# A change to a kernel

A Trainium2 kernel in raw Bass. Each change is traced through the code before it is run; then its result is given, and at the end why.

## The inputs

From the reference program:

~~~python
kernel_name = 'mk_audio_tower_d1_tok_audfeat512_r4_549df8'
~~~

The reference program's inputs, by name, type and shape:

~~~text
x: float32 [32, 1024, 48]
L0_tok_chan_w: float32 [64, 8]
L0_tok_chan_b: float32 [64, 8]
L0_tok_conv_w: float32 [128, 512, 8]
L0_tok_marker: float32 [128]
L0_attn_qkv_w: float32 [384, 128]
L0_attn_qkv_b: float32 [384]
L0_attn_out_w: float32 [128, 128]
L0_attn_out_b: float32 [128]
L0_ffn_Wg: float32 [128, 8]
L0_ffn_bg: float32 [8]
L0_ffn_W1: float32 [8, 128, 128]
L0_ffn_b1: float32 [8, 128]
L0_ffn_W2: float32 [8, 128, 128]
L0_ffn_b2: float32 [8, 128]
~~~

## The kernel

This version passes the check below. Parts that the changes do not touch are left out, as marked.

~~~python
from contextlib import ExitStack
import numpy as np
import concourse.bass as bass
from concourse import mybir
ALU = mybir.AluOpType
ACT = mybir.ActivationFunctionType
F32 = mybir.dt.float32
F32R = mybir.dt.float32r
I32 = mybir.dt.int32
AX = mybir.AxisListType
P = 128
BATCH, T_RAW, CHANS = 32, 1024, 48
PATCH, PER_CHAN, MAX_CHANS = 8, 8, 64
TOKENS = T_RAW // PATCH
HID = 128
HEADS, HD = 8, 16
EXPERTS = 8
KCH = PATCH * CHANS // P
GB = 4
GROUPS = BATCH // GB
GT = GB * TOKENS
TILES = BATCH + 1
MT = BATCH
# ... lines 24 to 29 stand in the diff
    for name, n in (("wg", EXPERTS), ("pe", HID), ("cos", TOKENS), ("sin", TOKENS), ("ident", P), ("headmask", HEADS),
                    ("headrows", P), ("rank", EXPERTS), ("cw", KCH * PER_CHAN), ("cb", KCH * PER_CHAN),
                    ("marker", HID), ("bias", 5), ("ob", HID), ("bg", EXPERTS),
                    ("b1", EXPERTS), ("parity", 2), ("low_key", 1), ("hide_high", 1),
                    ("row_parity", 2), ("low_row", 1)):
        COLS[name] = (at, n)
        at += n
    return at
NCOLS = _columns()
def audio_tower_kernel(nc, xt, convw, consts, wqkv, wo, w1, w2, b2bd, out):
    parts_dram = nc.dram_tensor("parts_dram", [GROUPS, 2, HEADS, 2, HD, GT], F32).ap()
    km_dram = nc.dram_tensor("km_dram", [HEADS, HD], F32).ap()
    ctx = ExitStack()
    with ctx:
        def sb(name, shape, dt=F32):
            return ctx.enter_context(nc.sbuf_tensor(name, shape, dt))
        def sem(name):
            return ctx.enter_context(nc.semaphore(name))
        cst = sb("cst", [P, NCOLS])
        def const(name):
            at, n = COLS[name]
            return cst[:, at:at + n]
# ... lines 52 to 55 left out
        pe_bias = sb("pe_bias", [P, HID])
        x_sb = sb("x_sb", [P, XSLOTS, KCH, GT])
        h = sb("h", [P, TILES, HID])
        stats = sb("stats", [P, TILES, 6])
# ... lines 60 to 63 left out
        wo_sb = sb("wo_sb", [P, HID])
        ident_r = sb("ident_r", [P, P], F32R)
        ones_head = sb("ones_head", [P, 2, 32])
        xn = sb("xn", [P, 2, GB, HID])
        xnT = sb("xnT", [P, 2, GT])
        xnT_m = sb("xnT_m", [P, 1])
        rope_a = sb("rope_a", [P, 2, GB, TOKENS])
        rope_b = sb("rope_b", [P, 2, GB, TOKENS])
        q32 = sb("q32", [P, GB, TOKENS])
        k_all = sb("k_all", [P, BATCH, TOKENS])
        v_all = sb("v_all", [P, BATCH, HID])
# ... lines 75 to 79 left out
        negmax = sb("negmax", [P, 2, HEADS])
        negm = [sb(f"negm{s}", [P, P], F32R) for s in range(2)]
        probs = sb("probs", [P, 2, HEADS, TOKENS])
# ... lines 83 to 88 stand in the diff
        qm = sb("qm", [P, 2])
        km_pad = sb("km_pad", [P, P])
        km_rows = sb("km_rows", [P, HEADS // 2])
# ... lines 92 to 94 left out
        qm_shift = sb("qm_shift", [P, 2 * 120 + HEADS])
        vm_heads, bv_wide = cbw[:, 0, :], cbw[:, 1, :]
        qm_tiled = cbw[:, 2, :].rearrange("p (a h) -> p a h", h=HEADS)
        vm_row = sb("vm_row", [1, HID])
# ... lines 99 to 101 left out
        mq = sb("mq", [P, 2, 4])
        attT_m = sb("attT_m", [P, BATCH])
        conv_flat = conv_sb[:, :, :, :].rearrange("p a b c -> p (a b c)")
# ... lines 105 to 117 stand in the diff
        gate = x_flat[:, at + TE:at + 2 * TE].rearrange("p (n e) -> p n e", n=TILES)
# ... lines 119 to 125 stand in the diff
            return banks[:, n:n + k, :].rearrange("p a b -> p (a b)")
# ... lines 127 to 130 left out
        x_in = [sem(f"x_in{s}") for s in range(XSLOTS)]
        memsets_done = sem("memsets_done")
        pool_memsets = sem("pool_memsets")
        dve_chain = sem("dve_chain")
# ... lines 135 to 143 left out
        stats_done = sem("stats_done")
# ... lines 145 to 155 left out
        ready = {k: sem(f"{k}_ready") for k in ("xnT", "q", "qp", "k", "kp", "v", "smk", "out")}
        taken = {k: sem(f"{k}_taken") for k in ("xnT", "q", "qp", "k", "kp", "v", "smk", "out")}
# ... lines 158 to 163 left out
        v_kept = sem("v_kept")
# ... lines 165 to 174 left out
        pv_done = sem("pv_done")
        norm_done = sem("norm_done")
        mq_step = sem("mq_step")
        mq_max = sem("mq_max")
        mq_exp = sem("mq_exp")
        mq_norm = sem("mq_norm")
        mq_copied = sem("mq_copied")
        mq_att = sem("mq_att")
        x2n_done = sem("x2n_done")
        x2t_ready = sem("x2t_ready")
        x2t_taken = sem("x2t_taken")
        x2_kept = sem("x2_kept")
        logits_ready = sem("logits_ready")
        logits_taken = sem("logits_taken")
        gap_done = sem("gap_done")
        gap_exp = sem("gap_exp")
        gate_done = sem("gate_done")
        wgrp_done = sem("wgrp_done")
        wT_ready = sem("wT_ready")
        wT_taken = sem("wT_taken")
        b2_ready = sem("b2_ready")
# ... lines 196 to 204 left out
        def groups(eng, step):
            step(0, 0)
            with eng.Fori(1, GROUPS - 4, 2) as g:
                step(g, 1)
# ... lines 209 to 214 stand in the diff
            sp.dma_start(conv_sb[:, :, :, :], convw).then_inc(conv_in, 16)
            for g in range(XSLOTS):
                sp.dma_start(x_sb[:, g, :, :], xt[g]).then_inc(x_in[g], 16)
            sp.dma_start(wqkv_sb[:, :, :], wqkv).then_inc(weights_in, 16)
            sp.dma_start(wo_sb[:, :], wo).then_inc(weights_in, 16)
            for g in range(XSLOTS, GROUPS):
                sp.wait_ge(tok_done, g - XSLOTS + 1)
                sp.dma_start(x_sb[:, g - XSLOTS, :, :], xt[g]).then_inc(x_in[g - XSLOTS], 16)
# ... lines 223 to 246 left out
            def hold(signal, value):
                sp.wait_ge(signal, value)
                if not isinstance(value, int):
                    sp.sem_inc(sp_held, 1)
# ... lines 251 to 294 left out
        def _(pool):
            def hold(signal, value):
                pool.wait_ge(signal, value)
                if not isinstance(value, int):
                    pool.sem_inc(pool_held, 1)
            for s in range(2):
                pool.memset(q_stack[s][:, :, :, :].bitcast(F32), 0.0).then_inc(pool_memsets, 1)
            def stage_a(g, s, first):
# ... lines 303 to 308 left out
                for which, halves in ((0, ("q", "qp")), (1, ("k", "kp"))):
# ... lines 310 to 324 left out
                    pool.tensor_tensor(lo, x32, hi, ALU.subtract).then_inc(done, 1)
                if not isinstance(g, int) or g >= 1:
                    keep_v(g - 1, 1 - s)
            def keep_v(g, s):
                hold(taken["v"], g + 1)
                pool.tensor_copy(v_all[:, bass.ds(g * GB, GB), :], v_fix[:, s]).then_inc(v_kept, 1)
# ... lines 331 to 335 left out
            keep_v(GROUPS - 1, 1)
# ... lines 337 to 362 stand in the diff
            def take_v(g, s):
                act.wait_ge(ready["v"], g + 1)
                if not isinstance(g, int) or g >= 2:
                    act.wait_ge(v_kept, g - 1)
                nc.scalar.copy(v_fix[:, s], bank(7).rearrange("p (b n) -> p b n", b=GB)).then_inc(taken["v"], 1)
            def take_smk(g):
                act.wait_ge(ready["smk"], g + 1)
                nc.scalar.copy(smk_sb[:, bass.ds(g * GB, GB), :], bank(7).rearrange("p (b n) -> p b n", b=GB)[:, :, 0:HEADS]
                               ).then_inc(taken["smk"], 1)
            def exps(n, b, late):
                act.wait_ge(scored, n + 1)
                if late:
                    act.wait_ge(pv_done, n - 1)
# ... lines 376 to 379 left out
                at, _ = COLS["hide_high"]
                nc.scalar.activation(pmk_hid[:, b % 2, :], mk, ACT.Exp, bias=cst[:, at:at + 1],
                                     scale=SCALE).then_inc(exp_done, 1)
            def step(g, s):
                static = isinstance(g, int)
                for b in range(GB):
                    exps(g * GB + b, b, not static or g * GB + b >= 2)
                    if b == 0 and not (static and g + 2 >= GROUPS):
                        take_xnT(g + 2, s)
                    if b == 0 and not (static and g + 1 >= GROUPS):
# ... lines 390 to 449 stand in the diff
            links = [0]
            def link(ins):
                links[0] += 1
                ins.then_inc(dve_chain, 1)
                dve.wait_ge(dve_chain, links[0])
            v.memset(ones[:, :], 1.0).then_inc(h_done, 1)
            v.memset(km_pad[:, :], 0.0).then_inc(taken["out"], 1)
            v.memset(qm_shift[:, :], 0.0).then_inc(h_done, 1)
# ... lines 458 to 468 left out
            for table, acc in (("cb", cbw), ("cw", weff)):
                at, _ = COLS[table]
                for d in range(PER_CHAN):
                    for j in range(KCH):
# ... lines 473 to 476 left out
                        else:
                            ins = v.scalar_tensor_tensor(out=acc[:, j, :], in0=conv_sb[:, j, d, :], scalar=w,
# ... lines 479 to 503 left out
            def layernorm_scales(first, n):
                tiles = bass.ds(first, n)
                me, se, mo, so = (stats[:, tiles, c] for c in (1, 2, 4, 5))
                t = [ln_tmp[:, c, 0:n] for c in range(5)]
                y = rstd[:, tiles]
                v.tensor_tensor(t[0], me, mo, ALU.add)
                v.tensor_tensor(t[1], me, mo, ALU.subtract)
                link(v.tensor_tensor(t[2], se, so, ALU.add))
                link(v.tensor_tensor(t[3], t[1], t[1], ALU.mult))
                link(v.scalar_tensor_tensor(out=t[1], in0=t[3], scalar=float(HID) / 4, in1=t[2],
                                            op0=ALU.mult, op1=ALU.add))
# ... lines 515 to 521 stand in the diff
                    link(v.scalar_tensor_tensor(out=y, in0=t[2], scalar=1.5, in1=y,
                                                op0=ALU.add, op1=ALU.mult))
                link(v.scalar_tensor_tensor(out=shift[:, tiles], in0=t[0], scalar=-0.5, in1=y,
                                            op0=ALU.mult, op1=ALU.mult))
            dve.wait_ge(stats_done, GROUPS)
            layernorm_scales(0, TILES)
            def normalize(dst, n):
                return v.tensor_scalar(dst, h[:, bass.ds(n, 1), :].rearrange("p a n -> p (a n)"),
                                       rstd[:, bass.ds(n, 1)], shift[:, bass.ds(n, 1)], ALU.mult, ALU.add)
            normalize(xn[:, 1, 0, :], MT).then_inc(setup_xn, 1)
            dve.wait_ge(setup_ready, 1)
            v.tensor_copy(xnT_m[:, :], bank(3)[:, 0:1]).then_inc(setup_taken, 1)
            bias_at, _ = COLS["bias"]
# ... lines 535 to 544 left out
            v.tensor_scalar(qm_shift[:, 120:120 + HEADS], const("headmask"), qm[:, 0:1], None, ALU.mult)
# ... lines 546 to 617 left out
            def stack_km():
                dve.wait_ge(km_in, 8 * 16)
                low, _ = COLS["low_row"]
                at, _ = COLS["row_parity"]
# ... lines 622 to 635 left out
                take(name, 1)
# ... lines 637 to 642 stand in the diff
                ahead = not (static and g + 2 >= GROUPS)
                last = static and g == GROUPS - 1
# ... lines 645 to 647 left out
                split_pmk(n, 0)
# ... lines 649 to 660 stand in the diff
                    negmax_of(n + 4, 0, 1 - s, g + 2, True)
# ... lines 662 to 749 stand in the diff
                    t = h[0:rows, bass.ds(g * GB + b, 1), :].rearrange("p a n -> p (a n)")
                    w = gate[0:rows, bass.ds(g * GB + b, 1), e]
                    ins = v.scalar_tensor_tensor(out=t, in0=bank(2 + e % 2)[0:rows, b * P:b * P + P],
# ... lines 753 to 770 stand in the diff
            pe.wait_ge(memsets_done, 1)
# ... lines 772 to 806 left out
            def project(name, g, s):
# ... lines 808 to 814 left out
                mm(bank(7 if c % 2 == 0 else 6), wqkv_sb[:, c, :], xnT[:, s, :], start=True,
                   stop=True).then_inc(ready[name], 1)
            def project_v(g, s):
                pe.wait_ge(taken["smk"], g + 1)
# ... lines 819 to 821 left out
                ins.then_inc(ready["v"], 1)
            def marker_scores(g):
                pe.wait_ge(taken["k"], g + 1)
                pe.wait_ge(q_split, g + 1)
                for b in range(GB):
# ... lines 827 to 838 stand in the diff
                                 start=(e == 0), stop=(e == 1))
                ins.then_inc(ready["out"], 1)
# ... lines 841 to 871 left out
            def weigh(n, b, s):
# ... lines 873 to 882 left out
                for e in range(2):
                    for r in range(HEADS // 2):
# ... lines 885 to 890 stand in the diff
                return (g - s) * (8 * NQ) + 16 * NQ, (g - s) * (8 * NK) + 16 * NK
# ... lines 892 to 903 left out
            def step(g, s):
                static = isinstance(g, int)
                first = static and g == 0
                ahead = not (static and g + 2 >= GROUPS)
                last = static and g == GROUPS - 1
                n = g * GB
                score(n, 0, s)
                if not first:
                    weigh(n - 1, GB - 1, 1 - s)
                score_max(n + 2, 2, s, None)
                if ahead:
# ... lines 915 to 926 stand in the diff
                    score_max(n + 4, 0, 1 - s, landed(g + 1, 1 - s))
# ... lines 928 to 1001 stand in the diff
                mm(bank(e % 2)[:, 0:cols], w1_sb[:, e, :], x2T[:, bass.ds(g * GT, cols)], start=True,
                   stop=True).then_inc(hid_ready, 1)
            def expert_out(n, e, tiles, rows, late):
# ... lines 1005 to 1007 left out
                for b in range(tiles):
# ... lines 1009 to 1048 stand in the diff
    from concourse import bacc
    from concourse.bass_utils import run_bass_kernel_spmd
# ... lines 1051 to 1057 left out
    def rows(t):
# ... lines 1059 to 1063 left out
    half = HD // 2
# ... lines 1065 to 1076 left out
    bias = np.stack([b[0], b[0][swap], b[1], b[1][swap], b[2]], 1)
# ... lines 1078 to 1105 left out
~~~

## The check

Each version is built for the chip and then run in the instruction-level simulator with its race detector on. The run must end, and the outputs must be finite and agree with the reference within bounds. A version can fail by a data race, a semaphore race, a deadlock, NaN or inf, wrong values, a read of memory that it has not written, or a refusal by the build. The simulator fills memory that was never written with NaN and refuses most reads of bytes that still belong to an earlier tile.

## Change 1, to the kernel above

~~~diff
--- before.py
+++ after.py
@@ -24,6 +24,7 @@
 EPS = 1e-5
 SCALE = HD ** -0.5
 XSLOTS = 4
+EARLY = 5
 COLS = {}
 def _columns():
     at = 0
@@ -83,6 +84,7 @@
         pmk = sb("pmk", [P, 2, TOKENS])
         pmk_hid = sb("pmk_hid", [P, 2, TOKENS], F32R)
         pmk_parts = sb("pmk_parts", [P, 2, TOKENS], F32R)
+        rec = sb("rec", [P, 2, TOKENS])
         attT = sb("attT", [P, 2, GB, 2, TOKENS])
         wo_head = sb("wo_head", [P, 2, HID])
         obias = sb("obias", [P, HID])
@@ -105,13 +107,13 @@
         w1_sb = conv_flat[:, 0:EXPERTS * HID].rearrange("p (e n) -> p e n", e=EXPERTS)
         w2_sb = conv_flat[:, EXPERTS * HID:2 * EXPERTS * HID].rearrange("p (e n) -> p e n", e=EXPERTS)
         b2_sb = conv_flat[:, 2 * EXPERTS * HID:(2 * EXPERTS + GB) * HID].rearrange("p (b n) -> p b n", b=GB)
-        rec = x_sb[:, XSLOTS - 1, 0, 0:2 * TOKENS].rearrange("p (s n) -> p s n", s=2)
         x_flat = x_sb[:, :, :, :].rearrange("p a b c -> p (a b c)")
         x2T = x_flat[:, 0:TILES * P]
-        pmq = x_flat[:, 0:2 * (P + 1)].rearrange("p (a n) -> p a n", a=2)
-        pmm = x_flat[0:1, 7 * P:9 * P].rearrange("p (a n) -> p a n", a=2)
-        pmqT = x_flat[:, 3 * P:5 * P].rearrange("p (a n) -> p a n", a=2)
-        mq_sel = x_flat[:, 5 * P:5 * P + BATCH * HEADS].rearrange("p (b h) -> p b h", b=BATCH)
+        ra, rb = (t[:, :, :, :].rearrange("p a b c -> p (a b c)") for t in (rope_a, rope_b))
+        pmq = ra[:, 0:2 * (P + 1)].rearrange("p (a n) -> p a n", a=2)
+        pmm = ra[0:1, 4 * P:6 * P].rearrange("p (a n) -> p a n", a=2)
+        pmqT = rb[:, 0:2 * P].rearrange("p (a n) -> p a n", a=2)
+        mq_sel = rb[:, 2 * P:2 * P + BATCH * HEADS].rearrange("p (b h) -> p b h", b=BATCH)
         TE = TILES * EXPERTS
         at = TILES * P
         logits = x_flat[:, at:at + TE].rearrange("p (n e) -> p n e", n=TILES)
@@ -119,7 +121,7 @@
         gt = x_flat[:, at + 2 * TE:at + 6 * TE].rearrange("p (a n e) -> p a n e", a=4, n=TILES)
         gs = x_flat[:, at + 6 * TE:at + 7 * TE].rearrange("p (a n) -> p a n", a=8)
         hid = probs[:, :, :, :].rearrange("p a b c -> p a (b c)")[:, :, 0:GT]
-        wgrp = pe_bias[:, 0:2 * GB * EXPERTS].rearrange("p (s n) -> p s n", s=2)
+        wgrp = pe_bias[:, 0:GB * EXPERTS]
         wgrpT = sb("wgrpT", [P, P])
         banks = ctx.enter_context(nc.psum_tensor("banks", [P, 8, 512], F32))
         def bank(n, k=1):
@@ -209,6 +211,20 @@
                 step(g + 1, 0)
             for g in range(GROUPS - 3, GROUPS):
                 step(g, g % 2)
+        def between(steps, g, e):
+            if isinstance(g, int) and g < 3 and e % 3 == 1:
+                step = steps.get(3 * g + e // 3 + 1)
+                if step:
+                    step()
+        def ffn_groups(eng, experts):
+            for g in range(3):
+                experts(g)
+            with eng.Fori(3, GROUPS - 1, 1) as g:
+                experts(g)
+            experts(GROUPS - 1)
+            experts(GROUPS, BATCH)
+        def part(n):
+            return slice(0, EARLY * GB) if n == 0 else slice(EARLY * GB, TILES)
         @block.sync
         def _(sp):
             sp.dma_start(cst[:, :], consts).then_inc(consts_in, 16)
@@ -337,26 +353,39 @@
             def keep(g, s):
                 hold(x2t_taken, g + 1)
                 pool.tensor_copy(x2T[:, bass.ds(g * GT, GT)], xnT[:, s, :]).then_inc(x2_kept, 1)
-            with pool.Fori(0, GROUPS - 1, 2) as g:
+            def regroup(g):
+                if not isinstance(g, int) or g >= 1:
+                    hold(wT_ready, g)
+                pool.tensor_copy(wgrp[:, :].rearrange("p (b e) -> p b e", b=GB),
+                                 gate[:, bass.ds(g * GB, GB), :]).then_inc(wgrp_done, 1)
+            with pool.Fori(0, EARLY - 2, 2) as g:
                 keep(g, 0)
                 keep(g + 1, 1)
+            keep(EARLY - 1, 0)
+            pool.wait_ge(gate_done, 1)
+            regroup(0)
+            regroup(1)
+            for g in range(EARLY, GROUPS):
+                keep(g, g % 2)
+            regroup(2)
+            regroup(3)
             pool.wait_ge(x2t_taken, GROUPS + 1)
             pool.tensor_copy(x2T[:, GROUPS * GT:], xnT[:, 0, 0:P]).then_inc(x2_kept, 1)
-            pool.wait_ge(gate_done, 1)
-            def regroup(g, s):
-                if not isinstance(g, int):
-                    hold(wT_ready, g - 1)
-                pool.tensor_copy(wgrp[:, s, :].rearrange("p (b e) -> p b e", b=GB),
-                                 gate[:, bass.ds(g * GB, GB), :]).then_inc(wgrp_done, 1)
-            regroup(0, 0)
-            regroup(1, 1)
-            with pool.Fori(2, GROUPS - 1, 2) as g:
-                regroup(g, 0)
-                regroup(g + 1, 1)
+            regroup(4)
+            pool.wait_ge(gate_done, 2)
+            with pool.Fori(EARLY, GROUPS, 1) as g:
+                regroup(g)
         @block.scalar
         def _(act):
             act.wait_ge(consts_in, 16)
             nc.scalar.copy(ident_r[:, :], const("ident")).then_inc(ident_r_done, 1)
+            def take_x2(g):
+                s = g % 2
+                act.wait_ge(x2t_ready, g + 1)
+                if g >= 2:
+                    act.wait_ge(x2_kept, g - 1)
+                    act.wait_ge(logits_ready, g - 1)
+                nc.scalar.copy(xnT[:, s, :], bank(6)).then_inc(x2t_taken, 1)
             def take_xnT(g, s):
                 act.wait_ge(ready["xnT"], g + 1)
                 nc.scalar.copy(xnT[:, s, :], bank(6)).then_inc(taken["xnT"], 1)
@@ -390,60 +419,58 @@
                         take_v(g + 1, 1 - s)
                     if b == 3 and not (static and g + 2 >= GROUPS):
                         take_smk(g + 2)
+                    if static and g == GROUPS - 2 and b in (1, 2):
+                        take_x2(b - 1)
+                    if static and g == GROUPS - 1 and b < 3:
+                        take_x2(b + 2)
             take_xnT(0, 0)
             take_smk(0)
             take_v(0, 0)
             take_xnT(1, 1)
             take_smk(1)
             groups(act, step)
-            for half in range(2):
-                act.wait_ge(mq_max, half + 1)
-                nc.scalar.activation(pmq[:, half, :], bank(6 + half)[:, 0:P + 1], ACT.Exp,
-                                     bias=mq[:, half, 1:2], scale=SCALE,
-                                     accum_out=mq[:, half, 2:3]).then_inc(mq_exp, 1)
-            def take_x2(g, s):
-                act.wait_ge(x2t_ready, g + 1)
-                if not isinstance(g, int) or g >= 2:
-                    act.wait_ge(x2_kept, g - 1)
-                    act.wait_ge(logits_ready, g - 1)
-                nc.scalar.copy(xnT[:, s, :], bank(s)).then_inc(x2t_taken, 1)
-            take_x2(0, 0)
-            take_x2(1, 1)
-            with act.Fori(2, GROUPS - 1, 2) as g:
-                take_x2(g, 0)
-                take_x2(g + 1, 1)
-            act.wait_ge(x2t_ready, GROUPS + 1)
-            act.wait_ge(x2_kept, GROUPS - 1)
-            act.wait_ge(logits_ready, GROUPS - 1)
-            nc.scalar.copy(xnT[:, 0, 0:P], bank(0)[:, 0:P]).then_inc(x2t_taken, 1)
-            act.wait_ge(gap_done, 1)
-            nc.scalar.activation(gs[:, 3, :], gs[:, 2, :], ACT.Exp).then_inc(gap_exp, 1)
+            def gap_weight(n):
+                act.wait_ge(gap_done, n + 1)
+                t = part(n)
+                nc.scalar.activation(gs[:, 3, t], gs[:, 2, t], ACT.Exp).then_inc(gap_exp, 1)
+            gap_weight(0)
+            def marker_softmax():
+                for half in range(2):
+                    act.wait_ge(mq_max, half + 1)
+                    nc.scalar.activation(pmq[:, half, :], bank(7)[:, 256 * half:256 * half + P + 1], ACT.Exp,
+                                         bias=mq[:, half, 1:2], scale=SCALE,
+                                         accum_out=mq[:, half, 2:3]).then_inc(mq_exp, 1)
+            def take_last_x2():
+                act.wait_ge(x2t_ready, GROUPS + 1)
+                act.wait_ge(x2_kept, GROUPS - 1)
+                act.wait_ge(logits_ready, GROUPS - 1)
+                nc.scalar.copy(xnT[:, 0, 0:P], bank(6)[:, 0:P]).then_inc(x2t_taken, 1)
+            BETWEEN = {
+                1: lambda: (take_x2(5), marker_softmax()), 2: lambda: take_x2(6), 3: lambda: take_x2(7),
+                7: take_last_x2, 9: lambda: gap_weight(1),
+            }
             def gelu(n, e, cols, late):
                 act.wait_ge(hid_ready, n + 1)
                 if late:
                     act.wait_ge(y_ready, n - 1)
+                else:
+                    act.wait_ge(pv_done, BATCH)
                 at, _ = COLS["b1"]
                 nc.scalar.activation(hid[:, e % 2, 0:cols], bank(e % 2)[:, 0:cols], ACT.Gelu,
                                      bias=cst[:, at + e:at + e + 1]).then_inc(gelu_done, 1)
-            def experts(g, first=False):
+            def experts(g, cols=GT):
+                static = isinstance(g, int)
+                rows = GB * EXPERTS if cols == GT else EXPERTS
                 for e in range(EXPERTS):
-                    gelu(g * EXPERTS + e, e, GT, not first or e >= 2)
+                    gelu(g * EXPERTS + e, e, cols, not static or g >= 1 or e >= 2)
                     if e == 1:
                         act.wait_ge(wT_ready, g + 1)
-                        if not first:
+                        if not static or g >= 1:
                             act.wait_ge(b2_ready, g)
-                        nc.scalar.copy(wgrpT[0:GB * EXPERTS, :],
-                                       bank(5)[0:GB * EXPERTS, 0:P]).then_inc(wT_taken, 1)
-            experts(0, True)
-            with act.Fori(1, GROUPS, 1) as g:
-                experts(g)
-            for e in range(EXPERTS):
-                gelu(GROUPS * EXPERTS + e, e, BATCH, True)
-                if e == 1:
-                    act.wait_ge(wT_ready, GROUPS + 1)
-                    act.wait_ge(b2_ready, GROUPS)
-                    nc.scalar.copy(wgrpT[0:EXPERTS, 0:BATCH],
-                                   bank(5)[0:EXPERTS, 0:BATCH]).then_inc(wT_taken, 1)
+                        nc.scalar.copy(wgrpT[0:rows, 0:min(cols, P)],
+                                       bank(5)[0:rows, 0:min(cols, P)]).then_inc(wT_taken, 1)
+                    between(BETWEEN, g, e)
+            ffn_groups(act, experts)
         @block.vector
         def _(dve):
             v = nc.vector
@@ -515,7 +542,7 @@
                 link(v.tensor_scalar(t[4], t[1], 1.0 / HID, EPS, ALU.mult, ALU.add))
                 link(v.tensor_scalar(y.bitcast(I32), t[4].bitcast(I32), -0.5, float(0x5f3759df),
                                      ALU.mult, ALU.add))
-                for _ in range(4):
+                for _ in range(3):
                     link(v.tensor_tensor(t[1], y, y, ALU.mult))
                     link(v.scalar_tensor_tensor(out=t[2], in0=t[1], scalar=-0.5, in1=t[4],
                                                 op0=ALU.mult, op1=ALU.mult))
@@ -637,6 +664,50 @@
             stack_km()
             negmax_of(0, 0, 0, 1, False)
             negmax_of(1, 1, 0, None, False)
+            def x2(g):
+                s = g % 2
+                if g >= 2:
+                    dve.wait_ge(x2t_ready, g - 1)
+                else:
+                    dve.wait_ge(ready["xnT"], GROUPS)
+                for b in range(GB):
+                    ins = normalize(xn[:, s, b, :], g * GB + b)
+                ins.then_inc(x2n_done, 1)
+            def take_logits(g, n=GB):
+                dve.wait_ge(logits_ready, g + 1)
+                v.tensor_tensor(logits[:, g * GB:g * GB + n, :],
+                                bank(7)[:, 0:n * P].rearrange("p (b e) -> p b e", b=n)[:, :, 0:EXPERTS],
+                                const("bg").rearrange("p (a e) -> p a e", a=1).to_broadcast([P, n, EXPERTS]),
+                                ALU.add).then_inc(logits_taken, 1)
+            def wide(t):
+                n = t.shape[-1]
+                return t.rearrange("p (n a) -> p n a", a=1).to_broadcast([P, n, EXPERTS])
+            def best(scores, top, pick, tmp, t):
+                n = t.stop - t.start
+                rank = const("rank").rearrange("p (a e) -> p a e", a=1).to_broadcast([P, n, EXPERTS])
+                link(v.tensor_reduce(top, scores, AX.X, ALU.max))
+                link(v.tensor_tensor(tmp, scores, wide(top), ALU.is_equal))
+                link(v.tensor_tensor(tmp, tmp, rank, ALU.mult))
+                link(v.tensor_reduce(gs[:, 7, t], tmp, AX.X, ALU.max))
+                link(v.tensor_tensor(pick, tmp, wide(gs[:, 7, t]), ALU.is_equal))
+            def gates_up_to_gap(n):
+                t = part(n)
+                dve.wait_ge(logits_taken, EARLY if n == 0 else GROUPS + 1)
+                best(logits[:, t, :], gs[:, 0, t], gt[:, 0, t], gt[:, 2, t], t)
+                link(v.scalar_tensor_tensor(out=gt[:, 3, t], in0=gt[:, 0, t], scalar=-3.0e38,
+                                            in1=logits[:, t, :], op0=ALU.mult, op1=ALU.add))
+                best(gt[:, 3, t], gs[:, 1, t], gt[:, 1, t], gt[:, 2, t], t)
+                v.tensor_tensor(gs[:, 2, t], gs[:, 1, t], gs[:, 0, t], ALU.subtract).then_inc(gap_done, 1)
+            def gates_from_gap(n):
+                t = part(n)
+                dve.wait_ge(gap_exp, n + 1)
+                link(v.tensor_scalar(gs[:, 4, t], gs[:, 3, t], 1.0, None, ALU.add))
+                link(v.reciprocal(gs[:, 5, t], gs[:, 4, t]))
+                link(v.tensor_tensor(gs[:, 6, t], gs[:, 5, t], gs[:, 3, t], ALU.mult))
+                v.tensor_tensor(gt[:, 2, t], gt[:, 0, t], wide(gs[:, 5, t]), ALU.mult)
+                link(v.tensor_tensor(gt[:, 3, t], gt[:, 1, t], wide(gs[:, 6, t]), ALU.mult))
+                v.tensor_tensor(gate[:, t, :], gt[:, 2, t], gt[:, 3, t], ALU.add).then_inc(gate_done, 1)
+                dve.wait_ge(gate_done, n + 1)
             def dve_step(g, s):
                 static = isinstance(g, int)
                 first = static and g == 0
@@ -649,12 +720,23 @@
                 negmax_of(n + 2, 2, s, None, True)
                 if not (static and g + 3 >= GROUPS):
                     make_xn(g + 3, 1 - s)
+                if static and g == GROUPS - 2:
+                    dve.wait_ge(stats_done, GROUPS + g - 1)
+                    layernorm_scales(0, (g - 1) * GB)
+                    x2(0)
+                    x2(1)
+                if last:
+                    dve.wait_ge(stats_done, GROUPS + g - 1)
+                    layernorm_scales((g - 2) * GB, GB)
                 norm(n, 0, s)
                 split_pmk(n + 1, 1)
                 negmax_of(n + 3, 3, s, None, True)
                 if ahead:
                     take("q", g + 2)
                     take("qp", g + 2)
+                if last:
+                    take_logits(2)
+                    x2(4)
                 norm(n + 1, 1, s)
                 split_pmk(n + 2, 2)
                 if not last:
@@ -662,88 +744,67 @@
                 if ahead:
                     take("k", g + 2)
                     take("kp", g + 2)
+                if static and g == GROUPS - 2:
+                    take_logits(0)
+                    x2(2)
+                if last:
+                    take_logits(3)
+                    x2(5)
                 norm(n + 2, 2, s)
                 split_pmk(n + 3, 3)
                 if not last:
                     negmax_of(n + 5, 1, 1 - s, None, True)
                 if not first:
                     take_out(g - 1)
+                if static and g == GROUPS - 2:
+                    take_logits(1)
+                    x2(3)
+                if last:
+                    take_logits(4)
             groups(dve, dve_step)
             norm(BATCH - 1, 3, 1)
             take_out(GROUPS - 1)
+            gates_up_to_gap(0)
             for half in range(2):
                 dve.wait_ge(mq_step, half + 1)
-                link(v.tensor_reduce(mq[:, half, 0:1], bank(6 + half)[:, 0:P + 1], AX.X, ALU.max))
+                link(v.tensor_reduce(mq[:, half, 0:1], bank(7)[:, 256 * half:256 * half + P + 1], AX.X, ALU.max))
                 v.tensor_scalar(mq[:, half, 1:2], mq[:, half, 0:1], -SCALE, None,
                                 ALU.mult).then_inc(mq_max, 1)
-            for half in range(2):
-                dve.wait_ge(mq_exp, half + 1)
-                link(v.reciprocal(mq[:, half, 3:4], mq[:, half, 2:3]))
-                v.tensor_scalar(pmq[:, half, :], pmq[:, half, :], mq[:, half, 3:4], None,
-                                ALU.mult).then_inc(mq_norm, 1)
-            dve.wait_ge(mq_step, 3)
-            v.tensor_copy(pmqT[:, :, :], bank(4)[:, 0:2 * P].rearrange("p (a n) -> p a n", a=2))
-            v.tensor_copy(pmm[:, :, :],
-                          bank(5)[0:1, 0:2 * P].rearrange("p (a n) -> p a n", a=2)).then_inc(mq_copied, 1)
-            dve.wait_ge(mq_step, 4)
-            link(v.tensor_tensor(mq_sel[:, :, :],
-                                 bank(6)[:, 0:BATCH * HEADS].rearrange("p (b h) -> p b h", b=BATCH),
-                                 const("headmask").rearrange("p (a h) -> p a h", a=1)
-                                 .to_broadcast([P, BATCH, HEADS]), ALU.mult))
-            v.tensor_reduce(attT_m[:, :], mq_sel[:, :, :], AX.X, ALU.add).then_inc(mq_att, 1)
-            dve.wait_ge(mq_step, 5)
-            link(v.tensor_tensor(h[0:BATCH, MT, :], bank(7)[0:BATCH, 0:HID], h[0:BATCH, MT, :], ALU.add))
-            link(v.bn_stats(stats[:, MT, :], h[:, MT, :]))
-            dve.wait_ge(stats_done, 2 * GROUPS)
-            layernorm_scales(0, TILES)
-            def x2(g, s):
-                if not isinstance(g, int) or g >= 2:
-                    dve.wait_ge(x2t_ready, g - 1)
-                for b in range(GB):
-                    ins = normalize(xn[:, s, b, :], g * GB + b)
-                ins.then_inc(x2n_done, 1)
-            def take_logits(g, s, n=GB):
-                dve.wait_ge(logits_ready, g + 1)
-                at, _ = COLS["bg"]
-                v.tensor_tensor(logits[:, bass.ds(g * GB, n), :],
-                                bank(2 + s)[:, 0:n * P].rearrange("p (b e) -> p b e", b=n)[:, :, 0:EXPERTS],
-                                const("bg").rearrange("p (a e) -> p a e", a=1).to_broadcast([P, n, EXPERTS]),
-                                ALU.add).then_inc(logits_taken, 1)
-            x2(0, 0)
-            x2(1, 1)
-            take_logits(0, 0)
-            with dve.Fori(1, GROUPS - 2, 2) as g:
-                x2(g + 1, 0)
-                take_logits(g, 1)
-                x2(g + 2, 1)
-                take_logits(g + 1, 0)
-            dve.wait_ge(x2t_ready, GROUPS - 1)
-            normalize(xn[:, 0, 0, :], MT).then_inc(x2n_done, 1)
-            take_logits(GROUPS - 1, 1)
-            take_logits(GROUPS, 0, 1)
-            dve.wait_ge(logits_taken, GROUPS + 1)
-            def wide(t):
-                return t.rearrange("p (n a) -> p n a", a=1).to_broadcast([P, TILES, EXPERTS])
-            rank = const("rank").rearrange("p (a e) -> p a e", a=1).to_broadcast([P, TILES, EXPERTS])
-            def best(scores, top, pick, tmp):
-                link(v.tensor_reduce(top, scores, AX.X, ALU.max))
-                link(v.tensor_tensor(tmp, scores, wide(top), ALU.is_equal))
-                link(v.tensor_tensor(tmp, tmp, rank, ALU.mult))
-                link(v.tensor_reduce(gs[:, 7, :], tmp, AX.X, ALU.max))
-                link(v.tensor_tensor(pick, tmp, wide(gs[:, 7, :]), ALU.is_equal))
-            best(logits[:, :, :], gs[:, 0, :], gt[:, 0], gt[:, 2])
-            link(v.scalar_tensor_tensor(out=gt[:, 3], in0=gt[:, 0], scalar=-3.0e38, in1=logits[:, :, :],
-                                        op0=ALU.mult, op1=ALU.add))
-            best(gt[:, 3], gs[:, 1, :], gt[:, 1], gt[:, 2])
-            v.tensor_tensor(gs[:, 2, :], gs[:, 1, :], gs[:, 0, :], ALU.subtract).then_inc(gap_done, 1)
-            dve.wait_ge(gap_exp, 1)
-            link(v.tensor_scalar(gs[:, 4, :], gs[:, 3, :], 1.0, None, ALU.add))
-            link(v.reciprocal(gs[:, 5, :], gs[:, 4, :]))
-            link(v.tensor_tensor(gs[:, 6, :], gs[:, 5, :], gs[:, 3, :], ALU.mult))
-            v.tensor_tensor(gt[:, 2], gt[:, 0], wide(gs[:, 5, :]), ALU.mult)
-            link(v.tensor_tensor(gt[:, 3], gt[:, 1], wide(gs[:, 6, :]), ALU.mult))
-            v.tensor_tensor(gate[:, :, :], gt[:, 2], gt[:, 3], ALU.add).then_inc(gate_done, 1)
-            dve.wait_ge(gate_done, 1)
+            gates_from_gap(0)
+            def last_scales():
+                dve.wait_ge(stats_done, 2 * GROUPS)
+                layernorm_scales((GROUPS - 2) * GB, 2 * GB)
+                x2(6)
+            def marker_norm():
+                for half in range(2):
+                    dve.wait_ge(mq_exp, half + 1)
+                    link(v.reciprocal(mq[:, half, 3:4], mq[:, half, 2:3]))
+                    v.tensor_scalar(pmq[:, half, :], pmq[:, half, :], mq[:, half, 3:4], None,
+                                    ALU.mult).then_inc(mq_norm, 1)
+            def marker_copy():
+                dve.wait_ge(mq_step, 3)
+                v.tensor_copy(pmqT[:, :, :], bank(6)[:, 0:2 * P].rearrange("p (a n) -> p a n", a=2))
+                v.tensor_copy(pmm[:, :, :],
+                              bank(6)[0:1, 2 * P:4 * P].rearrange("p (a n) -> p a n", a=2)).then_inc(mq_copied, 1)
+            def marker_heads():
+                dve.wait_ge(mq_step, 4)
+                link(v.tensor_tensor(mq_sel[:, :, :],
+                                     bank(7)[:, 0:BATCH * HEADS].rearrange("p (b h) -> p b h", b=BATCH),
+                                     const("headmask").rearrange("p (a h) -> p a h", a=1)
+                                     .to_broadcast([P, BATCH, HEADS]), ALU.mult))
+                v.tensor_reduce(attT_m[:, :], mq_sel[:, :, :], AX.X, ALU.add).then_inc(mq_att, 1)
+            def marker_residual():
+                dve.wait_ge(mq_step, 5)
+                link(v.tensor_tensor(h[0:BATCH, MT, :], bank(6)[0:BATCH, 0:HID], h[0:BATCH, MT, :], ALU.add))
+                link(v.bn_stats(stats[:, MT, :], h[:, MT, :]))
+                layernorm_scales(MT, 1)
+                dve.wait_ge(x2t_ready, GROUPS - 1)
+                normalize(xn[:, 0, 0, :], MT).then_inc(x2n_done, 1)
+            BETWEEN = {
+                1: last_scales, 2: lambda: (take_logits(5), x2(7)), 3: lambda: (take_logits(6), marker_norm()),
+                4: lambda: (take_logits(7), marker_copy()), 5: marker_heads, 6: marker_residual,
+                8: lambda: (take_logits(GROUPS, 1), gates_up_to_gap(1)), 9: lambda: gates_from_gap(1),
+            }
             def add_y(m, e, g, tiles, rows):
                 dve.wait_ge(y_ready, m + 1)
                 for b in range(tiles):
@@ -753,18 +814,18 @@
                                                  scalar=w, in1=t, op0=ALU.mult, op1=ALU.add)
                 ins.then_inc(y_taken, 1)
                 dve.wait_ge(y_taken, m + 1)
-            def add_experts(g, tiles, rows):
+            def add_experts(g, cols=GT):
+                tiles, rows = (GB, P) if cols == GT else (1, BATCH)
                 for e in range(EXPERTS):
                     add_y(g * EXPERTS + e, e, g, tiles, rows)
+                    between(BETWEEN, g, e)
                     if e == 3:
                         dve.wait_ge(b2_ready, g + 1)
                         t = h[0:rows, bass.ds(g * GB, tiles), :]
                         v.tensor_tensor(t, bank(4)[0:rows, 0:tiles * P].rearrange("p (b n) -> p b n", b=tiles),
                                         t, ALU.add).then_inc(b2_taken, 1)
                         dve.wait_ge(b2_taken, g + 1)
-            with dve.Fori(0, GROUPS, 1) as g:
-                add_experts(g, GB, P)
-            add_experts(GROUPS, 1, BATCH)
+            ffn_groups(dve, add_experts)
         @block.tensor
         def _(pe):
             mm = nc.tensor.matmul
@@ -827,12 +888,14 @@
                     ins = mm(bank(7)[:, b * P:(b + 1) * P], q32[:, b, :], km_pad[:, :],
                              start=True, stop=True)
                 ins.then_inc(ready["smk"], 1)
-            def project_out(g, s, last=False):
+            def project_out(g, s, x2_before=0):
                 pe.wait_ge(norm_done, (g + 1) * GB)
-                if not last:
+                if isinstance(g, int) and g == GROUPS - 1:
+                    pe.wait_ge(taken["out"], g + 1)
+                elif x2_before:
+                    pe.wait_ge(x2t_taken, x2_before)
+                else:
                     pe.wait_ge(taken["kp"], g + 4)
-                else:
-                    pe.wait_ge(taken["out"], g + 1)
                 for b in range(GB):
                     for e in range(2):
                         ins = mm(bank(6)[:, b * P:(b + 1) * P], attT[:, s, b, e, :], wo_head[:, e, :],
@@ -885,6 +948,30 @@
                         ins = mm(od[32 * r:32 * r + 32, 256:384], ones_head[:, e, :],
                                  probs[:, b % 2, 2 * r + e, :], start=False, stop=(e == 1))
                 ins.then_inc(pv_done, 1)
+            def x2(g, before=None, count=None):
+                s = g % 2
+                pe.wait_ge(x2n_done, g + 1)
+                if before is not None:
+                    pe.wait_ge(before, count)
+                else:
+                    pe.wait_ge(x2t_taken, g)
+                for b in range(GB):
+                    ins = nc.tensor.transpose(bank(6)[:, b * P:(b + 1) * P], xn[:, s, b, :], ident)
+                ins.then_inc(x2t_ready, 1)
+            wg_at, _ = COLS["wg"]
+            def gate_logits(g, before=None, tiles=GB):
+                s = g % 2
+                pe.wait_ge(x2t_taken, g + 1)
+                if g == 0:
+                    pe.wait_ge(taken["v"], GROUPS)
+                else:
+                    pe.wait_ge(logits_taken, g)
+                if before is not None:
+                    pe.wait_ge(*before)
+                for b in range(tiles):
+                    ins = mm(bank(7)[:, b * P:(b + 1) * P], xnT[:, s, b * P:(b + 1) * P],
+                             cst[:, wg_at:wg_at + P], start=True, stop=True)
+                ins.then_inc(logits_ready, 1)
             def landed(g, s):
                 if isinstance(g, int):
                     return 16 * NQ * (g // 2 + 1), 16 * NK * (g // 2 + 1)
@@ -915,12 +1002,19 @@
                     transposes(g + 2, s)
                 if not last:
                     project_v(g + 1, 1 - s)
+                else:
+                    x2(2, taken["out"], g)
                 score(n + 1, 1, s)
                 weigh(n, 0, s)
                 score_max(n + 3, 3, s, None)
                 if ahead:
                     project("q", g + 2, s)
                     project("qp", g + 2, s)
+                elif not last:
+                    x2(0, taken["out"], g)
+                else:
+                    gate_logits(2)
+                    x2(3)
                 score(n + 2, 2, s)
                 weigh(n + 1, 1, s)
                 if not last:
@@ -928,74 +1022,64 @@
                 if ahead:
                     project("k", g + 2, s)
                     project("kp", g + 2, s)
+                elif not last:
+                    gate_logits(0)
+                    x2(1)
+                else:
+                    gate_logits(3)
+                    x2(4)
                 score(n + 3, 3, s)
                 weigh(n + 2, 2, s)
                 if not last:
                     score_max(n + 5, 1, 1 - s, None)
                 if not first:
-                    project_out(g - 1, 1 - s, not ahead)
+                    project_out(g - 1, 1 - s, {GROUPS - 2: 2, GROUPS - 1: 5}[g] if not ahead else 0)
                 if ahead:
                     marker_scores(g + 2)
+                else:
+                    gate_logits(1 if not last else 4)
             groups(pe, step)
             weigh(BATCH - 1, 3, 1)
-            project_out(GROUPS - 1, 1, True)
-            pe.wait_ge(taken["out"], GROUPS + 1)
+            project_out(GROUPS - 1, 1)
+            pe.wait_ge(logits_taken, EARLY)
             for half in range(2):
+                at = 256 * half
                 for b in range(16):
-                    mm(bank(6 + half)[:, 0:P], qm_shift[:, 120 - HEADS * b:248 - HEADS * b],
+                    mm(bank(7)[:, at:at + P], qm_shift[:, 120 - HEADS * b:248 - HEADS * b],
                        k_all[:, 16 * half + b, :], start=(b == 0), stop=(b == 15))
-                mm(bank(6 + half)[:, P:P + 1], qm_tiled[:, :, :].rearrange("p a h -> p (a h)"), qm[:, 1:2],
+                mm(bank(7)[:, at + P:at + P + 1], qm_tiled[:, :, :].rearrange("p a h -> p (a h)"), qm[:, 1:2],
                    start=True, stop=True).then_inc(mq_step, 1)
-            pe.wait_ge(norm_done, BATCH)
-            for half in range(2):
-                pe.wait_ge(mq_norm, half + 1)
-                nc.tensor.transpose(bank(4)[:, half * P:(half + 1) * P], pmq[:, half, 0:P], ident)
-                ins = mm(bank(5)[0:1, half * P:(half + 1) * P], pmq[:, half, P:P + 1], ident,
-                         start=True, stop=True)
-            ins.then_inc(mq_step, 1)
-            pe.wait_ge(mq_copied, 1)
-            pe.wait_ge(v_kept, GROUPS)
-            mm(bank(6)[:, 0:BATCH * HEADS], vm_row[:, :], pmm[:, :, :].rearrange("p a n -> p (a n)"),
-               start=True, stop=False, skip_group_check=True)
-            for b in range(BATCH):
-                ins = mm(bank(6)[:, b * HEADS:(b + 1) * HEADS], v_all[:, b, :],
-                         pmqT[:, :, :].rearrange("p a n -> p (a n)")[:, b * HEADS:(b + 1) * HEADS],
-                         start=False, stop=(b == BATCH - 1), skip_group_check=True)
-            ins.then_inc(mq_step, 1)
-            pe.wait_ge(mq_att, 1)
-            mm(bank(7)[0:BATCH, 0:HID], attT_m[:, :], wo_sb[:, :], start=True, stop=True).then_inc(mq_step, 1)
-            def x2(g, s):
-                pe.wait_ge(x2n_done, g + 1)
-                if not isinstance(g, int) or g >= 2:
-                    pe.wait_ge(x2t_taken, g - 1)
-                for b in range(GB):
-                    ins = nc.tensor.transpose(bank(s)[:, b * P:(b + 1) * P], xn[:, s, b, :], ident)
-                ins.then_inc(x2t_ready, 1)
-            wg_at, _ = COLS["wg"]
-            def gate_logits(g, s, tiles=GB):
-                pe.wait_ge(x2t_taken, g + 1)
-                if not isinstance(g, int) or g >= 1:
-                    pe.wait_ge(logits_taken, g)
-                for b in range(tiles):
-                    ins = mm(bank(2 + s)[:, b * P:(b + 1) * P], xnT[:, s, b * P:(b + 1) * P],
-                             cst[:, wg_at:wg_at + P], start=True, stop=True)
-                ins.then_inc(logits_ready, 1)
-            x2(0, 0)
-            x2(1, 1)
-            gate_logits(0, 0)
-            with pe.Fori(1, GROUPS - 2, 2) as g:
-                x2(g + 1, 0)
-                gate_logits(g, 1)
-                x2(g + 2, 1)
-                gate_logits(g + 1, 0)
-            pe.wait_ge(x2n_done, GROUPS + 1)
-            pe.wait_ge(x2t_taken, GROUPS - 1)
-            nc.tensor.transpose(bank(0)[:, 0:P], xn[:, 0, 0, :], ident).then_inc(x2t_ready, 1)
-            gate_logits(GROUPS - 1, 1)
-            gate_logits(GROUPS, 0, 1)
+            def marker_transposes():
+                pe.wait_ge(x2t_taken, GROUPS)
+                for half in range(2):
+                    pe.wait_ge(mq_norm, half + 1)
+                    nc.tensor.transpose(bank(6)[:, half * P:(half + 1) * P], pmq[:, half, 0:P], ident)
+                    ins = mm(bank(6)[0:1, (2 + half) * P:(3 + half) * P], pmq[:, half, P:P + 1], ident,
+                             start=True, stop=True)
+                ins.then_inc(mq_step, 1)
+            def marker_values():
+                pe.wait_ge(mq_copied, 1)
+                pe.wait_ge(logits_taken, GROUPS)
+                pe.wait_ge(v_kept, GROUPS)
+                mm(bank(7)[:, 0:BATCH * HEADS], vm_row[:, :], pmm[:, :, :].rearrange("p a n -> p (a n)"),
+                   start=True, stop=False, skip_group_check=True)
+                for b in range(BATCH):
+                    ins = mm(bank(7)[:, b * HEADS:(b + 1) * HEADS], v_all[:, b, :],
+                             pmqT[:, :, :].rearrange("p a n -> p (a n)")[:, b * HEADS:(b + 1) * HEADS],
+                             start=False, stop=(b == BATCH - 1), skip_group_check=True)
+                ins.then_inc(mq_step, 1)
+            def marker_out():
+                pe.wait_ge(mq_att, 1)
+                mm(bank(6)[0:BATCH, 0:HID], attT_m[:, :], wo_sb[:, :], start=True, stop=True).then_inc(mq_step, 1)
+            def last_x2():
+                pe.wait_ge(x2n_done, GROUPS + 1)
+                nc.tensor.transpose(bank(6)[:, 0:P], xn[:, 0, 0, :], ident).then_inc(x2t_ready, 1)
+            BETWEEN = {
+                1: lambda: x2(5, taken["out"], GROUPS + 1), 2: lambda: (gate_logits(5, (mq_exp, 2)), x2(6)),
+                3: lambda: (gate_logits(6), x2(7)), 4: lambda: (gate_logits(7), marker_transposes()),
+                5: marker_values, 6: marker_out, 7: last_x2, 8: lambda: gate_logits(GROUPS, (mq_att, 1), 1),
+            }
             pe.wait_ge(ffn_in, 48)
-            pe.wait_ge(x2_kept, GROUPS + 1)
-            pe.wait_ge(logits_taken, GROUPS + 1)
             def hidden(n, e, g, cols, late):
                 if late:
                     pe.wait_ge(gelu_done, n - 1)
@@ -1009,40 +1093,40 @@
                     ins = mm(bank(2 + e % 2)[0:rows, b * P:(b + 1) * P], hid[:, e % 2, b * P:b * P + rows],
                              w2_sb[:, e, :], start=True, stop=True)
                 ins.then_inc(y_ready, 1)
-            def gates_up(g, s, tiles, rows, late):
+            def gates_up(g, tiles, rows, late):
                 if tiles == GB:
                     pe.wait_ge(wgrp_done, g + 1)
                 if late:
                     pe.wait_ge(wT_taken, g)
-                src = wgrp[:, s, :] if tiles == GB else gate[0:BATCH, MT, :]
+                src = wgrp[:, :] if tiles == GB else gate[0:BATCH, MT, :]
                 idn = ident if tiles == GB else cst[0:BATCH, COLS["ident"][0]:COLS["ident"][0] + BATCH]
                 mm(bank(5)[0:tiles * EXPERTS, 0:rows], src, idn, start=True, stop=True).then_inc(wT_ready, 1)
-            def second_bias(g, s, tiles, rows, late):
+            def second_bias(g, tiles, rows, late):
                 pe.wait_ge(wT_taken, g + 1)
                 if late:
                     pe.wait_ge(b2_taken, g)
                 mm(bank(4)[0:rows, 0:tiles * P], wgrpT[:, 0:rows],
                    b2_sb[:, 0:tiles, :].rearrange("p b n -> p (b n)"), start=True,
                    stop=True).then_inc(b2_ready, 1)
-            def experts(g, s, tiles, rows, cols, first, nexts):
+            def experts(g, cols=GT):
+                tiles, rows = (GB, P) if cols == GT else (1, BATCH)
+                first = isinstance(g, int) and g == 0
                 for e in range(EXPERTS):
                     n = g * EXPERTS + e
                     if e < EXPERTS - 1:
                         hidden(n + 1, e + 1, g, cols, not first or e >= 1)
-                    elif nexts is not None:
-                        hidden(n + 1, 0, g + 1, nexts, True)
+                    elif cols == GT:
+                        pe.wait_ge(x2_kept, g + 2)
+                        hidden(n + 1, 0, g + 1, BATCH if isinstance(g, int) and g == GROUPS - 1 else GT, True)
                     expert_out(n, e, tiles, rows, not first or e >= 2)
                     if e == 0:
-                        gates_up(g, s, tiles, rows, not first)
+                        gates_up(g, tiles, rows, not first)
                     if e == 2:
-                        second_bias(g, s, tiles, rows, not first)
+                        second_bias(g, tiles, rows, not first)
+                    between(BETWEEN, g, e)
+            pe.wait_ge(x2_kept, 1)
             hidden(0, 0, 0, GT, False)
-            experts(0, 0, GB, P, GT, True, GT)
-            with pe.Fori(1, GROUPS - 2, 2) as g:
-                experts(g, 1, GB, P, GT, False, GT)
-                experts(g + 1, 0, GB, P, GT, False, GT)
-            experts(GROUPS - 1, 1, GB, P, GT, False, BATCH)
-            experts(GROUPS, 0, 1, BATCH, BATCH, False, None)
+            ffn_groups(pe, experts)
 def columns():
     return COLS
 def kernel(**inputs):
~~~

### Trace

**Step 1. The hunks in order.**
- Constants: `EARLY = 5`.
- Buffers: `rec` gets its own tile. `pmq`/`pmm` move to rope_a, and `pmqT`/`mq_sel` to rope_b. `wgrp` becomes one slot.
- Helpers: `between`, `ffn_groups`, `part`.
- Pool: `keep` and `regroup` are interleaved, with waits on x2t_taken, wT_ready and gate_done.
- ACT: `take_x2` now reads bank 6 and starts inside steps 6 and 7. The marker softmax reads bank 7 at offsets 0 and 256. `gap_weight` runs in two parts, and `gelu` gains a pv_done wait.
- DVE: three Newton rounds instead of four, `x2`/`take_logits` inside steps 6 and 7, gates in two parts, marker pieces between experts.
- PE: `project_out` waits change, x2 goes to bank 6, logits to bank 7, both marker score halves to bank 7, single-slot `gates_up`, and x2_kept waits per group.

**Step 2. Sizes.** rope_a holds 2*4*128 = 1024 words: pmq takes 0:258 and pmm 512:768. In rope_b, pmqT takes 0:256 and mq_sel 256:512. x_flat holds 4*3*512 = 6144 words. x2T ends at 4224 and gs at 4224+7*264 = 6072. The old rec at 4608 would lie over gate and gt, and its own tile removes that. Nothing overlaps.

**Step 3. Are the statistics complete when used?** The setup leaves stats_done at 8. At DVE step 6, take_out(0..4) have run, so the wait for 8+6-1 = 13 fits, and `layernorm_scales(0, 20)` covers groups 0..4. At step 7 the wait is 14 and tiles 20..23 follow. `last_scales` waits for 16 and does 24..31; the marker does 32. make_xn(7) ran in step 4, so no late reader wants the old rstd. The Newton seed error of about 3.4% falls to about 0.2%, then 5e-6, then below fp32 rounding. Three rounds suffice.

**Step 4. xn and xnT slots.** x2(0) and x2(1) wait `ready["xnT"], GROUPS`, so both xn slots are free. Later x2(g) waits x2t_ready g-1. ACT take_x2(0) overwrites xnT slot 0 after x2t_ready 1. PE issued group 6's projections before that transpose, and the Trainium skill (TensorE) says matmuls complete in program order. take_x2(1) follows project_v(7) in the same way. From g=2, x2_kept and logits_ready at g-1 guard both other readers.

**Step 5. Bank 6 in steps 6 and 7.** x2(0) waits taken["out"] 6, which is the memset's 1 plus take_out(0..4). project_out(5) waits x2t_taken 2. x2(2) waits taken["out"] 7, and x2(3) and x2(4) wait x2t_taken 3 and 4. project_out(6) waits x2t_taken 5, project_out(7) waits taken["out"] 8, and x2(5) waits 9. Every reader is finished before the next writer.

**Step 6. Can steps 6 and 7 deadlock?** Step 6: DVE produces x2n_done 1 and 2 before norm(24). PE x2(0) then gives x2t_ready 1, and ACT takes it after exps(25), whose score precedes x2(0). gate_logits(0) follows, with x2t_taken 1 and taken["v"] 8. DVE take_logits(0) comes after negmax_of(28), which does not need it. Step 7: gate_logits(2) needs x2t_taken 3, taken after exps(28), with x2_kept 1 from Pool and logits_ready 1. gate_logits(3) and (4) need 4 and 5, taken at b=1 and b=2. No cycle.

**Step 7. The between slots.** The index 3*g + e//3 + 1 at e = 1, 4, 7 gives 1..9 over g = 0..2.
- Slot 1: PE x2(5) gives x2t_ready 6; ACT takes it and writes mq_exp; DVE writes x2(6).
- Slot 2: PE gate_logits(5) waits mq_exp 2, then x2(6); DVE takes logits 5 and writes x2(7).
- Slot 3: x2(7) gives x2t_ready 8; DVE gives mq_norm 2.
- Slots 4..6: mq_step 3, 4 and 5 answer mq_copied and mq_att in order.
- Slots 7..9: x2t_ready 9, logits_ready 9, gap_done 2, gap_exp 2, gate_done 2.

Every wait is met by an earlier or equal slot on the other engine.

**Step 8. Pool.** Fori(0,3,2) makes keep(0..3), then keep(4). regroup(1) needs wT_ready 1, from gates_up(0). keep(5..7) need x2t_taken 6..8, which come inside g=0. regroup(2) needs wT_ready 2 and regroup(3) needs 3. The last keep needs x2t_taken 9, in slot 7 of g=2, after gates_up(2). regroup(4) needs wT_ready 4, whose gates_up(3) needs wgrp_done 4, already given. Groups 5..7 follow gate_done 2. PE's `x2_kept, g + 2` reaches 9 at g=7. It closes.

**Step 9. FFN start.** hid lies over probs; gelu 0 and 1 wait pv_done 32. PE reached norm_done 32 in project_out(7), so the attention PSUM reads counted by it are over before banks 2..5 are reused. The single wgrp is rewritten only after wT_ready g.

**Step 10. Bank 7 in the marker scores.** Previously the halves wrote `bank(6 + half)`. Now PE waits `logits_taken, EARLY` once, then runs:
`mm(bank(7)[:, at:at + P], ...)` 16 times, then `mm(bank(7)[:, at + P:at + P + 1], ...).then_inc(mq_step, 1)`.
With half=0, columns 0..128 are written and mq_step becomes 1. PE goes straight on to half=1, whose 17 matmuls write columns 256..384 of the same bank. There is no wait between the halves.

DVE runs `dve.wait_ge(mq_step, half + 1)` and, for half=0, `tensor_reduce(... bank(7)[:, 0:P + 1] ...)`. Its wait is for 1 only. Does anything else place the read after half 1? Before it stand take_out(7) and gates_up_to_gap(0), which wait on ready["out"], h_biased, taken["out"], logits_taken and dve_chain. None of these follows a half-1 matmul. Does anything hold PE's half 1 until mq_max 1? PE waits on nothing there.

The columns differ, yet the Trainium skill (PSUM) says a TensorE write and a VectorE read in one bank and quadrant collide even at disjoint columns, and that guarding must be by bank. All four quadrants are used by both.

Can they overlap in time? DVE has roughly a dozen short linked operations to do while PE has 34 matmuls, so the first reduce can plausibly fall inside half 1. In any case nothing orders them.

**Step 11. Neighbouring bank 7 reads.** ACT's softmax reads half 0 after mq_max 1. It also sits behind wT_ready 1, hence wgrp_done 1, hence gate_done 1, which DVE gives after mq_max 2. That pair is ordered. marker_transposes signals only after all four bank 6 writes, so it has no such gap. marker_values waits logits_taken 8, and gate_logits(8) waits mq_att.

**Step 12. Weighing.** Counts, slots and overlays close; no deadlock or unwritten read appears. One fault stands: PE's second-half score matmuls in bank 7 are not ordered against DVE's first-half maximum from bank 7. The values may still come out right if only bytes are compared, which leaves some chance of a pass. The forecast is a PSUM bank conflict reported as a race.

Verdict before the run: it fails with a data race (chance of passing: 24 in 100).

### Result

The version failed with a data race.

~~~text
PsumBankConflict: PSUM bank conflict (core 0): DVE READ(banks) and the earlier PE WRITE(banks) both use PSUM bank 7, partitions 0-31, and nothing orders them: the earlier instruction is PE instruction #1746 and engine DVE is only synchronized with PE instructions through #1729.
Prior Instruction I-4521 :  PE Matmult out=[dt.float32@banks_set+3968:[[4096, 128], [1, 1]]] in=[dt.float32@qm_set+1:[[2, 128], [1, 1]], dt.float32@cbw_set+256:[[384, 128], [1, 128]]] start_tensor_calc=True stop_tensor_calc=True tile_size=(128, 128) tile_position=(0, 0)  update:S[mq_step]++1
Current Instruction I-2179 : DVE TensorReduce wait:S[mq_step]>=1 out=[dt.float32@mq_set:[[8, 128], [1, 1]]] in=[dt.float32@banks_set+3584:[[4096, 128], [1, 129]]] op=AluOpType.max axis=AxisListType.X  update:S[dve_chain]++1
~~~

## Trying a fix

Step 10 found this. PE #1746 is the last half-1 matmul, at banks 3968, column 384 of bank 7; DVE's reduce starts at 3584, column 0. Its wait, `mq_step` at least 1, reaches only PE #1729, which ends half 0; 17 matmuls follow.

~~~diff
--- before.py
+++ after.py
@@ -767,5 +767,5 @@
             gates_up_to_gap(0)
             for half in range(2):
-                dve.wait_ge(mq_step, half + 1)
+                dve.wait_ge(mq_step, 2)
                 link(v.tensor_reduce(mq[:, half, 0:1], bank(7)[:, 256 * half:256 * half + P + 1], AX.X, ALU.max))
                 v.tensor_scalar(mq[:, half, 1:2], mq[:, half, 0:1], -SCALE, None,
~~~

Both reductions now follow PE's second increment of `mq_step`, so no half-1 write is open when DVE reads bank 7. PE needs only `logits_taken` at 5 for both halves, and DVE gave that earlier, so the wait adds no cycle. The third increment waits for `mq_norm`, after these reads. ACT's reads follow `gate_done` 1. The main risk is a later bank, slot or value fault in the new expert phase that this stop hid. Chance of passing: 84 in 100.

The patched version passed the check.

The pass confirms the cause and shows no second fault in the simulator; the patched version was not run on a chip. The patch cures the fault: both reductions now follow all 34 marker score matmuls. It gives up only the chance for DVE's half-0 maximum to run beside PE's half-1 matmuls. Both halves stay in bank 7, and the rest of the change stands. The printed code shows no other place to mend.

## Why change 1 failed

The rule that decides the case comes from the Trainium skill (PSUM): two engines in one bank and 32-partition quadrant must be ordered, whatever the addresses. Before the change, `bank(6 + half)` kept half 1's writes out of the bank that DVE was reading. On a chip, an overlap in time raises `PSUM_COLLISION` and can return wrong data, by the same page. Nothing in the failing code prevents the overlap.

The trace in hindsight. The forecast before the run was right, and by the reported cause. Step 10 decided it and holds. The result settles step 12's doubt whether the check compares only bytes: it reports a conflict by bank and partitions. The failing run stopped at this conflict, so it does not confirm all the closures in steps 3 to 9 and 11. The patched version's pass is consistent with them in the simulator.

To carry over. When results that had separate PSUM banks are packed into one bank, check that each read on another engine is ordered against every write to the same bank and quadrant, not just after the write of its own columns. Either the read waits for the last write in the batch, as in this patch, or the writes that are still to come wait for the read.
